# Per-sequence first layernorm and bias add folded into the attention pipeline, per-tile slot hand-over, and a larger expert-block group

A Trainium2 kernel in raw Bass, reviewed for correctness before it was run.

## The reference

~~~python
import numpy as np
import jax
import jax.numpy as jnp
def _softmax(x, axis=-1):
    return jax.nn.softmax(x, axis=axis)
def _gelu(x):
    return jax.nn.gelu(x, approximate=True)
def _silu(x):
    return jax.nn.silu(x)
def _sigmoid(x):
    return jax.nn.sigmoid(x)
def _layernorm(x, axis=-1, eps=1e-05):
    m = jnp.mean(x, axis=axis, keepdims=True)
    v = jnp.var(x, axis=axis, keepdims=True)
    return (x - m) / jnp.sqrt(v + eps)
def _scatter_add(tgt, idx, src, axis=0):
    return tgt.at[idx].add(src)
def _segment_sum(src, seg, n):
    return jax.ops.segment_sum(src, seg, n)
kernel_name = 'mk_seq_preln_d1_jaxref_r8_30298d'
def setup_inputs(seed: int=0):
    np.random.seed(seed)
    _w = jnp.asarray
    def _L0_attn_setup():
        import jax, jax.numpy as jnp
        import numpy as np
        D_MODEL = 128
        N_HEADS = 16
        D_HEAD = D_MODEL // N_HEADS
        B, L = (2, 256)
        key = jax.random.key(seed)
        ks = jax.random.split(key, 9)
        s = 1.0 / np.sqrt(D_MODEL)
        inp = {'x': jax.random.normal(ks[0], (B, L, D_MODEL), dtype=jnp.float32)}
        for i, name in enumerate(['wq', 'wk', 'wv', 'wo']):
            inp[name + '_w'] = jax.random.normal(ks[1 + 2 * i], (D_MODEL, D_MODEL), dtype=jnp.float32) * s
            inp[name + '_b'] = jax.random.normal(ks[2 + 2 * i], (D_MODEL,), dtype=jnp.float32) * 0.01
        return inp
    _L0_attn_in = _L0_attn_setup()
    def _L0_ffn_setup():
        import jax, jax.numpy as jnp
        import numpy as np
        NUM_EXPERTS = 8
        TOP_K = 2
        key = jax.random.key(seed)
        ks = jax.random.split(key, 6)
        B, S, D, H, E = (4, 128, 128, 256, NUM_EXPERTS)
        x = jax.random.normal(ks[0], (B, S, D), dtype=jnp.float32)
        Wg = jax.random.normal(ks[1], (D, E), dtype=jnp.float32) * 0.02
        W1 = jax.random.normal(ks[2], (E, D, H), dtype=jnp.float32) * 0.02
        b1 = jax.random.normal(ks[3], (E, H), dtype=jnp.float32) * 0.02
        W2 = jax.random.normal(ks[4], (E, H, D), dtype=jnp.float32) * 0.02
        b2 = jax.random.normal(ks[5], (E, D), dtype=jnp.float32) * 0.02
        return {'x': x, 'Wg': Wg, 'W1': W1, 'b1': b1, 'W2': W2, 'b2': b2}
    _L0_ffn_in = _L0_ffn_setup()
    _d = {'L0_attn_x': _L0_attn_in['x'], 'L0_attn_wq_w': _L0_attn_in['wq_w'], 'L0_attn_wq_b': _L0_attn_in['wq_b'], 'L0_attn_wk_w': _L0_attn_in['wk_w'], 'L0_attn_wk_b': _L0_attn_in['wk_b'], 'L0_attn_wv_w': _L0_attn_in['wv_w'], 'L0_attn_wv_b': _L0_attn_in['wv_b'], 'L0_attn_wo_w': _L0_attn_in['wo_w'], 'L0_attn_wo_b': _L0_attn_in['wo_b'], 'L0_ffn_Wg': _L0_ffn_in['Wg'], 'L0_ffn_W1': _L0_ffn_in['W1'], 'L0_ffn_b1': _L0_ffn_in['b1'], 'L0_ffn_W2': _L0_ffn_in['W2'], 'L0_ffn_b2': _L0_ffn_in['b2']}
    _x0 = _d['L0_attn_x']
    _d['L0_attn_x'] = jax.random.normal(jax.random.fold_in(jax.random.key(seed), 1), (8, 512, 128), dtype=_x0.dtype)
    del _x0
    return _d
def reference(L0_attn_x, L0_attn_wq_w, L0_attn_wq_b, L0_attn_wk_w, L0_attn_wk_b, L0_attn_wv_w, L0_attn_wv_b, L0_attn_wo_w, L0_attn_wo_b, L0_ffn_Wg, L0_ffn_W1, L0_ffn_b1, L0_ffn_W2, L0_ffn_b2):
    def _L0_attn_ref(x, wq_w, wq_b, wk_w, wk_b, wv_w, wv_b, wo_w, wo_b):
        import jax, jax.numpy as jnp
        import numpy as np
        D_MODEL = 128
        N_HEADS = 16
        D_HEAD = D_MODEL // N_HEADS
        B, L = (2, 256)
        b, l, d = x.shape
        h, dh = (N_HEADS, D_HEAD)
        def proj(w, bias):
            return (jnp.einsum('bld,ed->ble', x, w) + bias).reshape(b, l, h, dh).transpose(0, 2, 1, 3)
        Q, K, V = (proj(wq_w, wq_b), proj(wk_w, wk_b), proj(wv_w, wv_b))
        scores = jnp.einsum('bhld,bhsd->bhls', Q, K)
        causal = jnp.tril(jnp.ones((l, l), dtype=scores.dtype))
        out = jnp.einsum('bhls,bhsd->bhld', scores * causal, V)
        out = out.transpose(0, 2, 1, 3).reshape(b, l, d)
        return jnp.einsum('bld,ed->ble', out, wo_w) + wo_b
    def _L0_ffn_ref(x, Wg, W1, b1, W2, b2):
        import jax, jax.numpy as jnp
        import numpy as np
        NUM_EXPERTS = 8
        TOP_K = 2
        B, S, D = x.shape
        E, _, H = W1.shape
        OUT = W2.shape[2]
        xm = x.reshape(-1, D)
        logits = xm @ Wg
        probs = jax.nn.softmax(logits, axis=-1)
        topk_p, topk_i = jax.lax.top_k(probs, TOP_K)
        flat_e = topk_i.reshape(-1)
        flat_p = topk_p.reshape(-1)
        order = jnp.argsort(flat_e)
        tok_idx = order // TOP_K
        e_sorted = flat_e[order]
        p_sorted = flat_p[order]
        xs = xm[tok_idx]
        y = jnp.zeros((xs.shape[0], OUT), dtype=xs.dtype)
        for e in range(E):
            h = jax.nn.relu(xs @ W1[e] + b1[e])
            ye = h @ W2[e] + b2[e]
            m = (e_sorted == e)[:, None].astype(xs.dtype)
            y = y + m * ye
        y = y * p_sorted[:, None]
        out = jnp.zeros((B * S, OUT), dtype=y.dtype).at[tok_idx].add(y)
        return out.reshape(B, S, OUT)
    x = L0_attn_x
    x = x + _L0_attn_ref(_layernorm(x, axis=-1), L0_attn_wq_w, L0_attn_wq_b, L0_attn_wk_w, L0_attn_wk_b, L0_attn_wv_w, L0_attn_wv_b, L0_attn_wo_w, L0_attn_wo_b)
    x = x + _L0_ffn_ref(_layernorm(x, axis=-1), L0_ffn_Wg, L0_ffn_W1, L0_ffn_b1, L0_ffn_W2, L0_ffn_b2)
    return x
_drawn_inputs = setup_inputs
def setup_inputs(seed=0):
    import zlib
    import numpy as np
    out = dict(_drawn_inputs(seed))
    spreads = {}
    factors = {'L0_attn_wq_b': 5.877,
     'L0_attn_wk_b': 8.0,
     'L0_attn_wv_b': 8.0,
     'L0_attn_wo_b': 200.0,
     'L0_ffn_Wg': 21.42,
     'L0_ffn_W1': 24.238,
     'L0_ffn_b1': 178.831,
     'L0_ffn_W2': 8.0,
     'L0_ffn_b2': 200.0}
    for name, (base, spread) in spreads.items():
        noise = np.random.default_rng([zlib.crc32(name.encode()), seed]).standard_normal(out[name].shape)
        drawn = base * np.exp(spread * noise) if base else spread * noise
        out[name] = jnp.asarray(drawn.astype(out[name].dtype))
    for name, factor in factors.items():
        out[name] = (out[name] * factor).astype(out[name].dtype)
    return out
~~~

## The kernel before

This version passed the check below.

Parts that the change does not touch are left out, as marked.

~~~python
from contextlib import ExitStack
import concourse.bass as bass
from concourse import mybir
ALU = mybir.AluOpType
ACT = mybir.ActivationFunctionType
AX_X = mybir.AxisListType.X
F32 = mybir.dt.float32
BF16 = mybir.dt.bfloat16
I32 = mybir.dt.int32
U32 = mybir.dt.uint32
P = 128
HEADS = 16
DH = P // HEADS
EPS = 1e-5
def wait(eng, sem, value, most=None):
    if isinstance(value, int):
        value = value if most is None else min(value, most)
        if value <= 0:
            return
    eng.wait_ge(sem, value)
def run_slots(eng, stages, n_tiles, group, at_group=None):
    deepest = max(lag for lag, _ in stages)
    first = -(-deepest // group) * group + group
    for s in range(first):
        if at_group and s % group == 0:
            at_group(s // group)
        for lag, stage in stages:
            if s >= lag:
                stage((s - lag) // group, (s - lag) % group)
    with eng.Fori(first // group, n_tiles // group) as i:
        if at_group:
            at_group(i)
        for t in range(group):
            for lag, stage in stages:
                stage(i + (t - lag) // group, (t - lag) % group)
    for s in range(n_tiles, n_tiles + deepest):
        if at_group and s % group == 0:
            at_group(s // group)
        for lag, stage in stages:
            if s - lag < n_tiles:
                stage((s - lag) // group, (s - lag) % group)
def preln_linear_attention_moe(nc, x, w_qkv, b_qkv, b_q, w_o, b_o, w_gate, w1, b1, w2, b2, out):
    B, L, D = x.shape
    E, _, H = w1.shape
    T = L // P
    N = B * T
    TOKENS = N * P
    HC = H // P
    OUTER = D * DH
    K = 2
    ROW = D + 4
    REGION = TOKENS + P
    PAD_BLOCK = E * REGION
    NOWHERE = K * TOKENS
    G = 8
    HIDDEN, OUTPUT = 1, 3
    BLOCKS = -(-((K * TOKENS + E * (P - 1)) // P) // G) * G
    assert D == P and T == 4 and H == HC * P
    with ExitStack() as ctx:
        def sb(name, shape, dt=F32):
            return ctx.enter_context(nc.sbuf_tensor(name, shape, dt))
        def sem(name):
            return ctx.enter_context(nc.semaphore(name))
        dispatched = nc.dram_tensor("dispatched", [PAD_BLOCK + P, ROW], F32, kind="Internal").ap()
        returned = nc.dram_tensor("returned", [K * TOKENS, D], F32, kind="Internal").ap()
        ident = sb("ident", [P, P])
        causal = sb("causal", [P, P])
        earlier = sb("earlier", [P, P], BF16)
        ones = sb("ones", [P, P], BF16)
        headmask = sb("headmask", [P, P])
        eps = sb("eps", [P, 1])
        dest_in = sb("dest_in", [P, T, K])
        dest_from = sb("dest_from", [P, B])
        expert_no = sb("expert_no", [P, E])
        region_of = sb("region_of", [P, E])
        block_no = sb("block_no", [1, BLOCKS])
        block_row = sb("block_row", [1, BLOCKS])
        padding = sb("padding", [P, ROW])
        wqkv_sb = sb("wqkv_sb", [P, 3 * D])
        bqkv_bc = sb("bqkv_bc", [P, 3 * D])
        bq_col = sb("bq_col", [P, 1])
        wo_sb = sb("wo_sb", [P, D])
        bo_bc = sb("bo_bc", [P, D])
        wg_sb = sb("wg_sb", [P, E])
        w1_sb = sb("w1_sb", [P, E * H])
        b1_bc = sb("b1_bc", [P, E * H])
        w2_sb = sb("w2_sb", [P, HC, E * D])
        b2_bc = sb("b2_bc", [P, E * D])
        x_sb = sb("x_sb", [P, N * D])
        x2_sb = sb("x2_sb", [P, N * D])
        stats = sb("stats", [P, N, 6])
        mv = sb("mv", [P, N, 2])
        std = sb("std", [P, N])
        norm = sb("norm", [P, N * 2])
        back = sb("back", [P, N * K * D])
        chosen = sb("chosen", [P, N * K])
# ... lines 97 to 127 left out
        slot_f = sb("slot_f", [P, T, K])
        slot_next = sb("slot_next", [P, T * K], I32)
        slot = sb("slot", [P, T * K], I32)
        cnt_i = sb("cnt_i", [1, E], I32)
        end_row = sb("end_row", [1, E], I32)
# ... lines 133 to 148 left out
        ps = ctx.enter_context(nc.psum_tensor("ps", [P, 8, 512], F32))
# ... lines 150 to 164 left out
        consts, passed = sem("consts"), sem("passed")
        x_in = [sem(f"x_in{b}") for b in range(B)]
        w_att, w_ffn = sem("w_att"), sem("w_ffn")
        stats_raw, stats_done, std_done, rstd_done, norm_done = sem("stats_raw"), sem("stats_done"), sem("std_done"), sem("rstd_done"), sem("norm_done")
        xn_done, T1_done, xnT_done = sem("xn_done"), sem("T1_done"), sem("xnT_done")
        qkv_mm, qT_done, qkv_done = sem("qkv_mm"), sem("qT_done"), sem("qkv_done")
        outer_done, run_done, kv_done, state_done = sem("outer_done"), sem("run_done"), sem("kv_done"), sem("state_done")
        prod_done, o_done, oT_mm, oT_done = sem("prod_done"), sem("o_done"), sem("oT_mm"), sem("oT_done")
        att_mm, xb_done, x2_done = sem("att_mm"), sem("xb_done"), sem("x2_done")
        stats2_raw, stats2_done, std2_done, rstd2_done, norm2_done = (
            sem("stats2_raw"), sem("stats2_done"), sem("std2_done"), sem("rstd2_done"), sem("norm2_done"))
# ... lines 176 to 180 left out
        psum_done, before_done, before_h_done = sem("psum_done"), sem("before_done"), sem("before_h_done")
        place_done, placeof_done, slotf_done, slot_done = sem("place_done"), sem("placeof_done"), sem("slotf_done"), sem("slot_done")
        slots_taken = sem("slots_taken")
        dispatch_done = [sem(f"dispatch_done{t}") for t in range(T)]
        cnt_mm, table_step, end_row_done, table_done, pads_done = sem("cnt_mm"), sem("table_step"), sem("end_row_done"), sem("table_done"), sem("pads_done")
        xt_in = [sem(f"xt_in{t}") for t in range(G)]
        TX_done, xT_done, z_mm, z_done, TH_done, hT_done, y_mm, y_done = (
            sem("TX_done"), sem("xT_done"), sem("z_mm"), sem("z_done"), sem("TH_done"), sem("hT_done"), sem("y_mm"), sem("y_done"))
        dest_done = sem("dest_done")
        return_done = [sem(f"return_done{t}") for t in range(G)]
        back_in = [sem(f"back_in{b}") for b in range(B)]
        first_added, both_added = sem("first_added"), sem("both_added")
        stored = sem("stored")
        def tile(buf, b, t):
            return buf[:, bass.ds((T * b + t) * P, P)]
        def norm_at(buf, b, t, w):
            return buf[:, bass.ds((T * b + t) * 2 + w, 1)]
        def bcast(ap):
            return ap.partition_broadcast(P)
        x_t = x.rearrange("b (t p) d -> b p t d", p=P)
        out_t = out.rearrange("b (t p) d -> b p t d", p=P)
        back_t = returned.rearrange("(b t p k) d -> b p t (k d)", b=B, t=T, k=K)
        N_FILLS = 14
        N_CONSTS = N_FILLS + 11
        block = ctx.enter_context(nc.Block())
        def apart(eng):
            eng.sem_inc(passed, 1)
        def read(engine, numbers, most):
            return nc.values_load_multi_w_load_instructions(
                numbers, engines=[engine], min_val=0, max_val=most,
                skip_runtime_bounds_check_because="the table's steps bound them")[1]
        @block.sync
        def _(sp):
            def load_x(b):
                return sp.dma_start(x_sb[:, b * T * D:(b + 1) * T * D].rearrange("p (t d) -> p t d", t=T), x_t[b])
            for b in range(B):
                load_x(b).then_inc(x_in[b], 16)
            sp.dma_start(wqkv_sb[:, :], w_qkv).then_inc(w_att, 16)
            sp.dma_start(bqkv_bc[:, :], bcast(b_qkv)).then_inc(w_att, 16)
            sp.dma_start(bq_col[:, :], b_q).then_inc(w_att, 16)
            sp.dma_start(wo_sb[:, :], w_o).then_inc(w_att, 16)
            sp.dma_start(bo_bc[:, :], bcast(b_o)).then_inc(w_att, 16)
            sp.dma_start(wg_sb[:, :], w_gate).then_inc(w_att, 16)
            sp.dma_start(w1_sb[:, :].rearrange("d (e h) -> d e h", e=E), w1.rearrange("e d h -> d e h")).then_inc(w_ffn, 16)
            sp.dma_start(b1_bc[:, :], bcast(b1)).then_inc(w_ffn, 16)
            for c in range(HC):
                sp.dma_start(w2_sb[:, c, :].rearrange("p (e d) -> p e d", e=E),
                             w2[:, c * P:(c + 1) * P, :].rearrange("e p d -> p e d")).then_inc(w_ffn, 16)
            sp.dma_start(b2_bc[:, :], bcast(b2)).then_inc(w_ffn, 16)
            sp.wait_ge(consts, N_CONSTS)
            sp.dma_start(dispatched[PAD_BLOCK:PAD_BLOCK + P, :], padding[:, :]).then_inc(pads_done, 16)
            sp.wait_ge(end_row_done, 1)
            for row in read(mybir.EngineType.SP, end_row[0:1, 0:E], PAD_BLOCK):
                sp.dma_start(dispatched[bass.ds(row, P), :], padding[:, :]).then_inc(pads_done, 16)
            sp.wait_ge(table_done, 3)
            sp.wait_ge(pads_done, 16 * (E + 1))
            for t in range(T):
                sp.wait_ge(dispatch_done[t], 16 * B * K)
            def load_block(i, t, row):
                wait(sp, TX_done, G * (i - 1) + t + 1)
                apart(sp)
                wait(sp, return_done[t], 16 * i)
                apart(sp)
                sp.dma_start(xt[:, t, :], dispatched[bass.ds(row, P), :]).then_inc(xt_in[t], 16)
            rows_at = read(mybir.EngineType.SP, row_at[0:1, 0:G], PAD_BLOCK)
            for t in range(G):
                load_block(0, t, rows_at[t])
            with sp.Fori(1, BLOCKS // G) as i:
                rows_at = read(mybir.EngineType.SP, row_at[0:1, bass.ds(G * i, G)], PAD_BLOCK)
                for t in range(G):
                    load_block(i, t, rows_at[t])
            for t in range(G):
                sp.wait_ge(return_done[t], 16 * (BLOCKS // G))
            for b in range(B):
                sp.dma_start(back[:, b * T * K * D:(b + 1) * T * K * D].rearrange("p (t f) -> p t f", t=T),
                             back_t[b]).then_inc(back_in[b], 16)
            for b in range(B):
                sp.wait_ge(both_added, (b + 1) * T)
                sp.dma_start(out_t[b], x2_sb[:, b * T * D:(b + 1) * T * D].rearrange("p (t d) -> p t d", t=T)).then_inc(stored, 16)
            sp.wait_ge(stored, 16 * B)
        @block.gpsimd
        def _(pool):
# ... lines 263 to 266 left out
            pool.memset(headmask[:, :], 1.0).then_inc(consts, 1)
            pool.memset(eps[:, :], EPS).then_inc(consts, 1)
            pool.memset(padding[:, :], 0.0).then_inc(consts, 1)
            pool.memset(picked_before[:, :], 0.0).then_inc(consts, 1)
# ... lines 271 to 275 left out
                      allow_small_or_imprecise_dtypes=True).then_inc(consts, 1)
            pool.iota(dest_in[:, :, :], pattern=[[P * K, T], [1, K]], base=0, channel_multiplier=K,
                      allow_small_or_imprecise_dtypes=True).then_inc(consts, 1)
            pool.iota(dest_from[:, :], pattern=[[T * P * K, B]], base=0, channel_multiplier=0,
                      allow_small_or_imprecise_dtypes=True).then_inc(consts, 1)
            pool.memset(rows[:, :, :, :], 0.0).then_inc(consts, 1)
            pool.wait_ge(consts, N_FILLS)
            pool.affine_select(out=ident[:, :], in_=ident[:, :], compare_op=ALU.not_equal, fill=1.0,
                               base=0, pattern=[[-1, P]], channel_multiplier=1).then_inc(consts, 1)
            pool.affine_select(out=causal[:, :], in_=causal[:, :], compare_op=ALU.is_ge, fill=0.0,
                               base=0, pattern=[[1, P]], channel_multiplier=-1).then_inc(consts, 1)
            pool.affine_select(out=earlier[:, :], in_=earlier[:, :], compare_op=ALU.is_ge, fill=0.0,
                               base=-1, pattern=[[1, P]], channel_multiplier=-1).then_inc(consts, 1)
            hm = headmask[:, :].rearrange("p (h a) -> p h a", h=HEADS)
            pool.affine_select(out=hm, in_=hm, compare_op=ALU.is_ge, fill=0.0,
                               base=0, pattern=[[-DH, HEADS], [0, DH]], channel_multiplier=1).then_inc(consts, 1)
            pool.iota(padding[:, D:ROW].bitcast(I32), pattern=[[0, ROW - D]], base=NOWHERE, channel_multiplier=0).then_inc(consts, 1)
            pool.iota(block_row[:, :], pattern=[[P, BLOCKS]], base=0, channel_multiplier=0,
                      allow_small_or_imprecise_dtypes=True).then_inc(consts, 1)
            pool.memset(one_row[:, :], 1.0).then_inc(consts, 1)
            pool.memset(picked_before_h[:, :], 0.0).then_inc(consts, 1)
            pool.memset(w1_at[:, :], 0).then_inc(consts, 1)
            pool.memset(w2_at[:, :], 0).then_inc(consts, 1)
            pool.wait_ge(consts, N_FILLS + 10)
            pool.affine_select(out=hm, in_=hm, compare_op=ALU.is_ge, fill=0.0,
                               base=DH - 1, pattern=[[DH, HEADS], [0, DH]], channel_multiplier=-1).then_inc(consts, 1)
            def outer_product(b, t):
                g = T * b + t
                wait(pool, qkv_done, g + 1)
                wait(pool, run_done, g + 1 - T)
                k = qkv[:, t, D:2 * D].rearrange("p (h a) -> p h a", h=HEADS).unsqueeze(3).to_broadcast([P, HEADS, DH, DH])
                v = qkv[:, t, 2 * D:3 * D].rearrange("p (h b) -> p h b", h=HEADS).unsqueeze(2).to_broadcast([P, HEADS, DH, DH])
                pool.tensor_tensor(outer[:, t, :].rearrange("p (h a b) -> p h a b", h=HEADS, a=DH), k, v,
                                   ALU.mult).then_inc(outer_done, 1)
            def take_slots(b, t):
                if t:
                    return
                wait(pool, slot_done, b + 1)
                for u in range(T):
                    wait(pool, dispatch_done[u], 16 * K * b)
                apart(pool)
                pool.tensor_copy(slot[:, :], slot_next[:, :]).then_inc(slots_taken, 1)
            def dispatch(b, t):
                wait(pool, slots_taken, b + 1)
                wait(pool, rows_done, K * (T * b + t + 1))
                wait(pool, dest_done, T * b + t + 1)
                apart(pool)
                for k in range(K):
                    pool.indirect_dma_start(
                        out=dispatched[:, :], out_offset=bass.IndirectOffsetOnAxis(ap=slot[:, t * K + k:t * K + k + 1], axis=0),
                        in_=rows[:, t, k, :], in_offset=None).then_inc(dispatch_done[t], 16)
            pool.wait_ge(w_att, 6 * 16)
            pool.wait_ge(consts, N_CONSTS)
            for b in range(B):
                seq = slice(b * T * D, (b + 1) * T * D)
                pool.wait_ge(x_in[b], 16)
                pool.tensor_tensor(x2_sb[:, seq].rearrange("p (t d) -> p t d", t=T), x_sb[:, seq].rearrange("p (t d) -> p t d", t=T),
                                   bo_bc[:, :].unsqueeze(1).to_broadcast([P, T, D]), ALU.add).then_inc(xb_done, 1)
            run_slots(pool, [(0, outer_product), (13, take_slots), (13, dispatch)], N, T)
            def send_back(i, t):
                wait(pool, y_done, G * i + t + 1)
                apart(pool)
                pool.indirect_dma_start(
                    out=returned[:, :], out_offset=bass.IndirectOffsetOnAxis(ap=xt[:, t, D:D + 1].bitcast(I32), axis=0),
                    in_=y_sb[:, t, :], in_offset=None,
                    bounds_check=K * TOKENS - 1, oob_is_err=False).then_inc(return_done[t], 16)
            with pool.Fori(0, BLOCKS // G) as i:
                for t in range(G):
                    send_back(i, t)
        @block.scalar
        def _(act):
            def normalize(b, t):
                g = T * b + t
                wait(act, T1_done, g + 1 - T)
                act.activation(xn[:, t, :], tile(x_sb, b, t), ACT.Identity, bias=norm_at(norm, b, t, 1),
                               scale=norm_at(norm, b, t, 0)).then_inc(xn_done, 1)
            def xnT_out(b, t):
                wait(act, T1_done, T * b + t + 1)
                wait(act, qkv_mm, T * b + t + 1 - T)
                act.activation(xnT[:, t, :], ps_T1, ACT.Identity).then_inc(xnT_done, 1)
            def qT_out(b, t):
                wait(act, qkv_mm, T * b + t + 1)
                wait(act, oT_mm, T * b + t + 1 - T)
                act.activation(qT[:, t, :], ps_qT, ACT.Identity, bias=bq_col[:, 0:1]).then_inc(qT_done, 1)
            def oT_out(b, t):
                wait(act, oT_mm, T * b + t + 1)
                wait(act, att_mm, T * b + t + 1 - T)
                act.activation(oT[:, t, :], ps_oT, ACT.Identity).then_inc(oT_done, 1)
            def deviation2(b, t):
                wait(act, stats2_done, T * b + t + 1)
                wait(act, rstd2_done, T * b + t + 1 - T)
                act.activation(std2[:, t:t + 1], mv2[:, t, 1:2], ACT.Sqrt, bias=eps[:, 0:1]).then_inc(std2_done, 1)
            def normalize2(b, t):
                wait(act, norm2_done, T * b + t + 1)
                wait(act, x2_done, T * b + t + 1)
                wait(act, T2_done, T * b + t + 1 - T)
                act.activation(xn2[:, t, :], tile(x2_sb, b, t), ACT.Identity, bias=norm_at(norm2, b, t, 1),
                               scale=norm_at(norm2, b, t, 0)).then_inc(xn2_done, 1)
            def rows_out(b, t):
                wait(act, dispatch_done[t], 16 * K * b)
                for k in range(K):
                    act.activation(rows[:, t, k, 0:D], tile(x2_sb, b, t), ACT.Identity, bias=norm_at(norm2, b, t, 1),
                                   scale=norm_at(norm2, b, t, 0)).then_inc(rows_done, 1)
            def xn2T_out(b, t):
                wait(act, T2_done, T * b + t + 1)
                wait(act, lg_mm, T * b + t + 1 - T)
                act.activation(xn2T[:, t, :], ps_T2, ACT.Identity).then_inc(xn2T_done, 1)
            def exponentials(b, t):
                if t == T - 1:
                    wait(act, shift_done, b + 1)
                    wait(act, topi_done, T * b)
                    wait(act, gsum_done, b)
                    act.activation(expd[:, :, :], shifted[:, :, :], ACT.Exp).then_inc(exp_done, 1)
            act.wait_ge(consts, N_CONSTS)
            act.wait_ge(stats_done, N)
            act.activation(std[:, :], mv[:, :, 1], ACT.Sqrt, bias=eps[:, 0:1]).then_inc(std_done, 1)
            act.wait_ge(norm_done, 1)
            act.wait_ge(w_att, 6 * 16)
            run_slots(act, [(11, exponentials), (9, normalize2), (2, qT_out), (1, xnT_out), (14, rows_out), (9, xn2T_out),
                            (7, deviation2), (0, normalize), (5, oT_out)], N, T)
            def xT_out(i, t):
                n = G * i + t
                wait(act, TX_done, n + 1)
                wait(act, z_mm, n + 1 - G)
                act.activation(xT[:, t, :], ps_x[t % 2], ACT.Identity).then_inc(xT_done, 1)
            def hT_out(i, t):
                n = G * i + t
                wait(act, TH_done, n + 1)
                wait(act, y_mm, n + 1 - G)
                act.activation(hT[:, t, :, :].rearrange("p c k -> p (c k)"), ps_h[t % 2], ACT.Relu).then_inc(hT_done, 1)
            run_slots(act, [(0, xT_out), (2, hT_out)], BLOCKS, G)
        @block.vector
        def _(dve):
            def qkv_out(b, t):
                g = T * b + t
                wait(dve, qkv_mm, g + 1)
                wait(dve, outer_done, g + 1 - T)
                wait(dve, kv_done, (T - 1) * b)
                dve.tensor_tensor(qkv[:, t, :], ps_qkv, bqkv_bc[:, :], ALU.add).then_inc(qkv_done, 1)
            def state_out(b, t):
                if t == 0:
                    return
                wait(dve, kv_done, (T - 1) * b + t)
                wait(dve, att_mm, T * b + t - 2)
                wait(dve, oT_mm, T * b + t + 1 - T)
                dve.tensor_tensor(state[:, t, :], ps_state, headmask[:, :], ALU.mult).then_inc(state_done, 1)
            def attend(b, t):
                g = T * b + t
                wait(dve, run_done, g + 1)
                wait(dve, o_done, g - 1)
                q = qkv[:, t, 0:D].rearrange("p (h a) -> p h a", h=HEADS).unsqueeze(3).to_broadcast([P, HEADS, DH, DH])
                run = ps_run[t % 2].rearrange("p u f -> p (u f)").rearrange("p (h a b) -> p h a b", h=HEADS, a=DH)
                dve.tensor_tensor(prod[:, t % 2, :].rearrange("p (h a b) -> p h a b", h=HEADS, a=DH), run, q,
                                  ALU.mult).then_inc(prod_done, 1)
            def attend_sum(b, t):
                g = T * b + t
                wait(dve, prod_done, g + 1)
                wait(dve, oT_mm, g + 1 - T)
                dve.tensor_reduce(o_sb[:, t, :].rearrange("p (h b) -> p h b", h=HEADS),
                                  prod[:, t % 2, :].rearrange("p (h a b) -> p h b a", h=HEADS, a=DH),
                                  AX_X, ALU.add).then_inc(o_done, 1)
            def add_residual(b, t):
                g = T * b + t
                wait(dve, att_mm, g + 1)
                dve.tensor_tensor(tile(x2_sb, b, t), ps_att, tile(x2_sb, b, t), ALU.add).then_inc(x2_done, 1)
            def stats2_out(b, t):
                g = T * b + t
                wait(dve, x2_done, g + 1)
                apart(dve)
                dve.bn_stats(stats2[:, t, :], tile(x2_sb, b, t)).then_inc(stats2_raw, 1)
            def mean2_out(b, t):
                g = T * b + t
                wait(dve, stats2_raw, g + 1)
                wait(dve, std2_done, g + 1 - T)
                apart(dve)
                dve.bn_aggr(mv2[:, t, :], stats2[:, t, :]).then_inc(stats2_done, 1)
            def scale2_out(b, t):
                g = T * b + t
                wait(dve, std2_done, g + 1)
                dve.reciprocal(norm_at(norm2, b, t, 0), std2[:, t:t + 1]).then_inc(rstd2_done, 1)
            def shift2_out(b, t):
                g = T * b + t
                wait(dve, rstd2_done, g + 1)
                dve.scalar_tensor_tensor(out=norm_at(norm2, b, t, 1), in0=mv2[:, t, 0:1], scalar=-1.0,
                                         in1=norm_at(norm2, b, t, 0), op0=ALU.mult, op1=ALU.mult).then_inc(norm2_done, 1)
            def destinations(b, t):
                wait(dve, dispatch_done[t], 16 * K * b)
                dve.tensor_scalar(rows[:, t, :, D:D + 1].bitcast(I32), dest_in[:, t, :].unsqueeze(2), dest_from[:, bass.ds(b, 1)], None,
                                  ALU.add).then_inc(dest_done, 1)
            def over_e(ap):
                return ap[:, :].unsqueeze(2).to_broadcast([P, T, E])
            def softmax_start(b, t):
                if t < T - 1:
                    return
                wait(dve, lg_mm, T * (b + 1))
                wait(dve, att_mm, T * b + t + 5, N)
                dve.tensor_reduce(gmax[:, :], ps_lg, AX_X, ALU.max).then_inc(gmax_done, 1)
                wait(dve, gmax_done, b + 1)
                dve.tensor_tensor(shifted[:, :, :], ps_lg, over_e(gmax), ALU.subtract).then_inc(shift_done, 1)
            def softmax_end(b, t):
                if t < T - 1:
                    return
                wait(dve, exp_done, b + 1)
                dve.tensor_reduce(gsum[:, :], expd[:, :, :], AX_X, ALU.add).then_inc(gsum_done, 1)
                for u in range(T):
                    dve.max(top[:, u, :], expd[:, u, :]).then_inc(top_done, 1)
                wait(dve, gsum_done, b + 1)
                dve.reciprocal(grec[:, :], gsum[:, :]).then_inc(grec_done, 1)
                for u in range(T):
                    wait(dve, top_done, T * b + u + 1)
                    apart(dve)
                    dve.max_index(top_i[:, u, :], top[:, u, :], expd[:, u, :]).then_inc(topi_done, 1)
                wait(dve, grec_done, b + 1)
                dve.tensor_tensor(chosen[:, bass.ds(T * b * K, T * K)].rearrange("p (t k) -> p t k", t=T), top[:, :, 0:K],
                                  grec[:, :].unsqueeze(2).to_broadcast([P, T, K]), ALU.mult).then_inc(chosen_done, 1)
                wait(dve, topi_done, T * (b + 1))
                dve.tensor_copy(top_f[:, :, :], top_i[:, :, 0:K]).then_inc(topf_done, 1)
            def count(b, t):
                if t < T - 1:
                    return
                wait(dve, topf_done, b + 1)
                dve.tensor_tensor(pick[:, :, :, :], top_f[:, :, :].unsqueeze(3).to_broadcast([P, T, K, E]),
                                  expert_no[:, :].unsqueeze(1).unsqueeze(1).to_broadcast([P, T, K, E]),
                                  ALU.is_equal).then_inc(pick_done, 1)
                wait(dve, pick_done, b + 1)
                wait(dve, place_mm, b)
                dve.tensor_tensor(picked[:, :, :], pick[:, :, 0, :], pick[:, :, 1, :], ALU.add).then_inc(picked_done, 1)
            def places(b, t):
                if t < T - 1:
                    return
                wait(dve, place_mm, b + 1)
                wait(dve, lg_mm, T * b + t + 3, N)
                wait(dve, att_mm, T * b + t + 7, N)
                dve.tensor_tensor(place[:, :, :], ps_place, region_of[:, :].unsqueeze(1).to_broadcast([P, T, E]),
                                  ALU.add).then_inc(place_done, 1)
                dve.tensor_reduce(picked_sum[:, :], picked[:, :, :].rearrange("p t e -> p e t"), AX_X, ALU.add).then_inc(psum_done, 1)
                wait(dve, place_done, b + 1)
                dve.tensor_tensor(place_of[:, :, :, :], pick[:, :, :, :], place[:, :, :].unsqueeze(2).to_broadcast([P, T, K, E]),
                                  ALU.mult).then_inc(placeof_done, 1)
                wait(dve, psum_done, b + 1)
                dve.tensor_tensor(picked_before[:, :], picked_before[:, :], picked_sum[:, :], ALU.add).then_inc(before_done, 1)
                wait(dve, placeof_done, b + 1)
                dve.tensor_reduce(slot_f[:, :, :], place_of[:, :, :, :], AX_X, ALU.add).then_inc(slotf_done, 1)
                wait(dve, before_done, b + 1)
                dve.tensor_copy(picked_before_h[:, :], picked_before[:, :]).then_inc(before_h_done, 1)
                wait(dve, slotf_done, b + 1)
                wait(dve, slots_taken, b)
                dve.tensor_copy(slot_next[:, :].rearrange("p (t k) -> p t k", t=T), slot_f[:, :, :]).then_inc(slot_done, 1)
            for b in range(B):
                dve.wait_ge(x_in[b], 16)
                for g in range(b * T, (b + 1) * T):
                    dve.bn_stats(stats[:, g, :], x_sb[:, g * D:(g + 1) * D]).then_inc(stats_raw, 1)
                for g in range(b * T, (b + 1) * T):
                    dve.wait_ge(stats_raw, g + 1)
                    dve.bn_aggr(mv[:, g, :], stats[:, g, :]).then_inc(stats_done, 1)
            dve.wait_ge(std_done, 1)
            norm_v = norm[:, :].rearrange("p (g w) -> p g w", w=2)
            dve.reciprocal(norm_v[:, :, 0], std[:, :]).then_inc(rstd_done, 1)
            dve.wait_ge(rstd_done, 1)
            dve.scalar_tensor_tensor(out=norm_v[:, :, 1], in0=mv[:, :, 0], scalar=-1.0, in1=norm_v[:, :, 0],
                                     op0=ALU.mult, op1=ALU.mult).then_inc(norm_done, 1)
            dve.wait_ge(w_att, 6 * 16)
            dve.wait_ge(consts, N_CONSTS)
            dve.wait_ge(xb_done, B)
            run_slots(dve, [(6, scale2_out), (3, attend_sum), (0, qkv_out), (1, state_out), (10, places), (8, softmax_start),
                            (4, add_residual), (6, shift2_out), (9, softmax_end), (9, count), (11, destinations),
                            (4, stats2_out), (2, attend), (4, mean2_out)], N, T)
            steps = 0
            def step(ins):
                nonlocal steps
                steps += 1
                ins.then_inc(table_step, 1)
                dve.wait_ge(table_step, steps)
            dve.wait_ge(cnt_mm, 1)
            dve.tensor_tensor(end_row[:, :], ps_cnt, region_of[0:1, :], ALU.add).then_inc(end_row_done, 1)
            step(dve.tensor_scalar(cnt_i[:, :], ps_cnt, float(P - 1), None, ALU.add))
            step(dve.tensor_scalar(cnt_i[:, :], cnt_i[:, :], P.bit_length() - 1, None, ALU.arith_shift_right))
            step(dve.tensor_copy(n_blocks[:, :], cnt_i[:, :]))
            step(dve.tensor_tensor_scan(end_block[:, :], one_row[:, :], n_blocks[:, :], 0.0, ALU.mult, ALU.add))
            dve.tensor_tensor(past[:, :, :], block_no[:, :].unsqueeze(2).to_broadcast([1, BLOCKS, E]),
                              end_block[:, :].unsqueeze(1).to_broadcast([1, BLOCKS, E]), ALU.is_ge).then_inc(table_step, 1)
            dve.tensor_scalar(jump[:, :], n_blocks[:, :], -float(P), float(REGION), ALU.mult, ALU.add).then_inc(table_step, 1)
            steps += 1
            dve.wait_ge(table_step, steps)
            dve.tensor_reduce(expert_f[:, :], past[:, :, :], AX_X, ALU.add).then_inc(table_step, 1)
            steps += 1
            dve.wait_ge(table_step, steps)
            dve.tensor_tensor(skipped[:, :, :], past[:, :, :], jump[:, :].unsqueeze(1).to_broadcast([1, BLOCKS, E]),
                              ALU.mult).then_inc(table_step, 1)
            steps += 1
            dve.wait_ge(table_step, steps)
            dve.tensor_scalar(w1_at[:, HIDDEN:HIDDEN + BLOCKS], expert_f[:, :], float(E - 1), float(H), ALU.min, ALU.mult).then_inc(table_done, 1)
            dve.tensor_scalar(w2_at[:, OUTPUT:OUTPUT + BLOCKS], expert_f[:, :], float(E - 1), float(D), ALU.min, ALU.mult).then_inc(table_done, 1)
            steps += 1
            dve.wait_ge(table_step, steps)
            step(dve.tensor_reduce(row_f[:, :], skipped[:, :, :], AX_X, ALU.add))
            step(dve.tensor_tensor(row_f[:, :], row_f[:, :], block_row[:, :], ALU.add))
            dve.tensor_scalar(row_at[:, :], row_f[:, :], float(PAD_BLOCK), None, ALU.min).then_inc(table_done, 1)
            dve.wait_ge(table_done, 2)
            dve.wait_ge(w_ffn, (3 + HC) * 16)
            at = {}
            def experts_of_group(i):
# ... lines 578 to 584 left out
            def y_out(i, t):
# ... lines 586 to 588 left out
                dve.tensor_tensor(y_sb[:, t, :], ps_y[t % 2], b2_bc[:, bass.ds(at[OUTPUT][(t + OUTPUT) % G], D)], ALU.add).then_inc(y_done, 1)
            run_slots(dve, [(HIDDEN, z_out), (OUTPUT, y_out)], BLOCKS, G, experts_of_group)
            for b in range(B):
                dve.wait_ge(back_in[b], 16)
                for k in range(K):
                    for t in range(T):
# ... lines 595 to 598 left out
                        dve.scalar_tensor_tensor(out=dst, in0=back[:, (g * K + k) * D:(g * K + k + 1) * D],
                                                 scalar=chosen[:, g * K + k:g * K + k + 1], in1=dst,
                                                 op0=ALU.mult, op1=ALU.add).then_inc(both_added if k else first_added, 1)
        @block.tensor
        def _(pe):
# ... lines 604 to 623 left out
            def sum_state(b, t):
                if t == 0:
                    return
                wait(pe, qkv_done, T * b + t)
                wait(pe, state_done, (T - 1) * b + t - 1)
# ... lines 629 to 663 left out
            def rank(b, t):
                if t < T - 1:
                    return
                wait(pe, picked_done, b + 1)
                wait(pe, x2_done, T * b + t + 6, N)
# ... lines 669 to 678 left out
            pe.wait_ge(w_att, 6 * 16)
            run_slots(pe, [(1, project), (0, transpose1), (2, sum_state), (9, gate), (11, rank), (5, project_out),
                           (8, transpose2), (3, running_sums), (4, o_transposed)], N, T)
            pe.wait_ge(before_h_done, B)
# ... lines 683 to 706 left out
            def output(i, t):
# ... lines 708 to 712 left out
                mm.then_inc(y_mm, 1)
            run_slots(pe, [(0, transpose_x), (HIDDEN, hidden), (2, transpose_h), (OUTPUT, output)], BLOCKS, G, experts_of_group)
_OUT = (8, 512, 128)
def kernel(L0_attn_x, L0_attn_wq_w, L0_attn_wq_b, L0_attn_wk_w, L0_attn_wk_b, L0_attn_wv_w, L0_attn_wv_b,
# ... lines 717 to 735 left out
    args = {name: nc.dram_tensor(name, a.shape, mybir.dt.from_np(a.dtype), kind="ExternalInput").ap()
            for name, a in arrays.items()}
    out = nc.dram_tensor("out", _OUT, F32, kind="ExternalOutput").ap()
    preln_linear_attention_moe(nc, out=out, **args)
    result = run_bass_kernel_spmd(nc, [arrays], core_ids=[0])
    return result.results[0]["out"]
~~~

## The change

The change shortens the start-up of the kernel. The first layernorm's statistics, deviation and scale, and the residual bias add, are no longer finished for all eight sequences before the pipeline starts; a new `at_slot` hook in `run_slots` spreads them over the first slots, and the input loads are reordered so the attention weights arrive early. Dispatch slots are handed over tile by tile instead of once per sequence. The expert phase now runs in groups of 12 blocks, so its loops take fewer trips.

~~~diff
--- before.py
+++ after.py
@@ -17,17 +17,19 @@
         value = value if most is None else min(value, most)
         if value <= 0:
             return
     eng.wait_ge(sem, value)
-def run_slots(eng, stages, n_tiles, group, at_group=None):
+def run_slots(eng, stages, n_tiles, group, at_group=None, at_slot=None):
     deepest = max(lag for lag, _ in stages)
     first = -(-deepest // group) * group + group
     for s in range(first):
         if at_group and s % group == 0:
             at_group(s // group)
         for lag, stage in stages:
             if s >= lag:
                 stage((s - lag) // group, (s - lag) % group)
+        if at_slot:
+            at_slot(s)
     with eng.Fori(first // group, n_tiles // group) as i:
         if at_group:
             at_group(i)
         for t in range(group):
@@ -51,9 +53,9 @@
     ROW = D + 4
     REGION = TOKENS + P
     PAD_BLOCK = E * REGION
     NOWHERE = K * TOKENS
-    G = 8
+    G = 12
     HIDDEN, OUTPUT = 1, 3
     BLOCKS = -(-((K * TOKENS + E * (P - 1)) // P) // G) * G
     assert D == P and T == 4 and H == HC * P
     with ExitStack() as ctx:
@@ -212,16 +214,17 @@
         @block.sync
         def _(sp):
             def load_x(b):
                 return sp.dma_start(x_sb[:, b * T * D:(b + 1) * T * D].rearrange("p (t d) -> p t d", t=T), x_t[b])
-            for b in range(B):
-                load_x(b).then_inc(x_in[b], 16)
+            load_x(0).then_inc(x_in[0], 16)
             sp.dma_start(wqkv_sb[:, :], w_qkv).then_inc(w_att, 16)
             sp.dma_start(bqkv_bc[:, :], bcast(b_qkv)).then_inc(w_att, 16)
             sp.dma_start(bq_col[:, :], b_q).then_inc(w_att, 16)
             sp.dma_start(wo_sb[:, :], w_o).then_inc(w_att, 16)
             sp.dma_start(bo_bc[:, :], bcast(b_o)).then_inc(w_att, 16)
             sp.dma_start(wg_sb[:, :], w_gate).then_inc(w_att, 16)
+            for b in range(1, B):
+                load_x(b).then_inc(x_in[b], 16)
             sp.dma_start(w1_sb[:, :].rearrange("d (e h) -> d e h", e=E), w1.rearrange("e d h -> d e h")).then_inc(w_ffn, 16)
             sp.dma_start(b1_bc[:, :], bcast(b1)).then_inc(w_ffn, 16)
             for c in range(HC):
                 sp.dma_start(w2_sb[:, c, :].rearrange("p (e d) -> p e d", e=E),
@@ -307,17 +310,14 @@
                 v = qkv[:, t, 2 * D:3 * D].rearrange("p (h b) -> p h b", h=HEADS).unsqueeze(2).to_broadcast([P, HEADS, DH, DH])
                 pool.tensor_tensor(outer[:, t, :].rearrange("p (h a b) -> p h a b", h=HEADS, a=DH), k, v,
                                    ALU.mult).then_inc(outer_done, 1)
             def take_slots(b, t):
-                if t:
-                    return
                 wait(pool, slot_done, b + 1)
-                for u in range(T):
-                    wait(pool, dispatch_done[u], 16 * K * b)
+                wait(pool, dispatch_done[t], 16 * K * b)
                 apart(pool)
-                pool.tensor_copy(slot[:, :], slot_next[:, :]).then_inc(slots_taken, 1)
+                pool.tensor_copy(slot[:, t * K:(t + 1) * K], slot_next[:, t * K:(t + 1) * K]).then_inc(slots_taken, 1)
             def dispatch(b, t):
-                wait(pool, slots_taken, b + 1)
+                wait(pool, slots_taken, T * b + t + 1)
                 wait(pool, rows_done, K * (T * b + t + 1))
                 wait(pool, dest_done, T * b + t + 1)
                 apart(pool)
                 for k in range(K):
@@ -325,14 +325,16 @@
                         out=dispatched[:, :], out_offset=bass.IndirectOffsetOnAxis(ap=slot[:, t * K + k:t * K + k + 1], axis=0),
                         in_=rows[:, t, k, :], in_offset=None).then_inc(dispatch_done[t], 16)
             pool.wait_ge(w_att, 6 * 16)
             pool.wait_ge(consts, N_CONSTS)
-            for b in range(B):
+            def add_bias(b):
+                if b >= B:
+                    return
                 seq = slice(b * T * D, (b + 1) * T * D)
                 pool.wait_ge(x_in[b], 16)
                 pool.tensor_tensor(x2_sb[:, seq].rearrange("p (t d) -> p t d", t=T), x_sb[:, seq].rearrange("p (t d) -> p t d", t=T),
                                    bo_bc[:, :].unsqueeze(1).to_broadcast([P, T, D]), ALU.add).then_inc(xb_done, 1)
-            run_slots(pool, [(0, outer_product), (13, take_slots), (13, dispatch)], N, T)
+            run_slots(pool, [(0, outer_product), (13, take_slots), (13, dispatch)], N, T, at_slot=add_bias)
             def send_back(i, t):
                 wait(pool, y_done, G * i + t + 1)
                 apart(pool)
                 pool.indirect_dma_start(
@@ -345,8 +347,9 @@
         @block.scalar
         def _(act):
             def normalize(b, t):
                 g = T * b + t
+                wait(act, norm_done, b + 1)
                 wait(act, T1_done, g + 1 - T)
                 act.activation(xn[:, t, :], tile(x_sb, b, t), ACT.Identity, bias=norm_at(norm, b, t, 1),
                                scale=norm_at(norm, b, t, 0)).then_inc(xn_done, 1)
             def xnT_out(b, t):
@@ -386,14 +389,17 @@
                     wait(act, topi_done, T * b)
                     wait(act, gsum_done, b)
                     act.activation(expd[:, :, :], shifted[:, :, :], ACT.Exp).then_inc(exp_done, 1)
             act.wait_ge(consts, N_CONSTS)
-            act.wait_ge(stats_done, N)
-            act.activation(std[:, :], mv[:, :, 1], ACT.Sqrt, bias=eps[:, 0:1]).then_inc(std_done, 1)
-            act.wait_ge(norm_done, 1)
+            def deviation1(b):
+                if b < B:
+                    act.wait_ge(stats_done, T * (b + 1))
+                    act.activation(std[:, b * T:(b + 1) * T], mv[:, b * T:(b + 1) * T, 1], ACT.Sqrt, bias=eps[:, 0:1]).then_inc(std_done, 1)
+            deviation1(0)
+            deviation1(1)
             act.wait_ge(w_att, 6 * 16)
             run_slots(act, [(11, exponentials), (9, normalize2), (2, qT_out), (1, xnT_out), (14, rows_out), (9, xn2T_out),
-                            (7, deviation2), (0, normalize), (5, oT_out)], N, T)
+                            (7, deviation2), (0, normalize), (5, oT_out)], N, T, at_slot=lambda s: deviation1(s + 2))
             def xT_out(i, t):
                 n = G * i + t
                 wait(act, TX_done, n + 1)
                 wait(act, z_mm, n + 1 - G)
@@ -436,8 +442,9 @@
                                   AX_X, ALU.add).then_inc(o_done, 1)
             def add_residual(b, t):
                 g = T * b + t
                 wait(dve, att_mm, g + 1)
+                wait(dve, xb_done, b + 1)
                 dve.tensor_tensor(tile(x2_sb, b, t), ps_att, tile(x2_sb, b, t), ALU.add).then_inc(x2_done, 1)
             def stats2_out(b, t):
                 g = T * b + t
                 wait(dve, x2_done, g + 1)
@@ -518,29 +525,37 @@
                 dve.tensor_reduce(slot_f[:, :, :], place_of[:, :, :, :], AX_X, ALU.add).then_inc(slotf_done, 1)
                 wait(dve, before_done, b + 1)
                 dve.tensor_copy(picked_before_h[:, :], picked_before[:, :]).then_inc(before_h_done, 1)
                 wait(dve, slotf_done, b + 1)
-                wait(dve, slots_taken, b)
+                wait(dve, slots_taken, T * b)
                 dve.tensor_copy(slot_next[:, :].rearrange("p (t k) -> p t k", t=T), slot_f[:, :, :]).then_inc(slot_done, 1)
-            for b in range(B):
+            def mean1_out(b):
                 dve.wait_ge(x_in[b], 16)
                 for g in range(b * T, (b + 1) * T):
                     dve.bn_stats(stats[:, g, :], x_sb[:, g * D:(g + 1) * D]).then_inc(stats_raw, 1)
                 for g in range(b * T, (b + 1) * T):
                     dve.wait_ge(stats_raw, g + 1)
                     dve.bn_aggr(mv[:, g, :], stats[:, g, :]).then_inc(stats_done, 1)
-            dve.wait_ge(std_done, 1)
-            norm_v = norm[:, :].rearrange("p (g w) -> p g w", w=2)
-            dve.reciprocal(norm_v[:, :, 0], std[:, :]).then_inc(rstd_done, 1)
-            dve.wait_ge(rstd_done, 1)
-            dve.scalar_tensor_tensor(out=norm_v[:, :, 1], in0=mv[:, :, 0], scalar=-1.0, in1=norm_v[:, :, 0],
-                                     op0=ALU.mult, op1=ALU.mult).then_inc(norm_done, 1)
+            def scale1_out(b):
+                norm_v = norm[:, b * T * 2:(b + 1) * T * 2].rearrange("p (g w) -> p g w", w=2)
+                dve.wait_ge(std_done, b + 1)
+                dve.reciprocal(norm_v[:, :, 0], std[:, b * T:(b + 1) * T]).then_inc(rstd_done, 1)
+                dve.wait_ge(rstd_done, b + 1)
+                dve.scalar_tensor_tensor(out=norm_v[:, :, 1], in0=mv[:, b * T:(b + 1) * T, 0], scalar=-1.0, in1=norm_v[:, :, 0],
+                                         op0=ALU.mult, op1=ALU.mult).then_inc(norm_done, 1)
+            def normalize_ahead(s):
+                if 0 < s < B:
+                    scale1_out(s)
+                if s + 2 < B:
+                    mean1_out(s + 2)
+            for b in range(2):
+                mean1_out(b)
+            scale1_out(0)
             dve.wait_ge(w_att, 6 * 16)
             dve.wait_ge(consts, N_CONSTS)
-            dve.wait_ge(xb_done, B)
             run_slots(dve, [(6, scale2_out), (3, attend_sum), (0, qkv_out), (1, state_out), (10, places), (8, softmax_start),
                             (4, add_residual), (6, shift2_out), (9, softmax_end), (9, count), (11, destinations),
-                            (4, stats2_out), (2, attend), (4, mean2_out)], N, T)
+                            (4, stats2_out), (2, attend), (4, mean2_out)], N, T, at_slot=normalize_ahead)
             steps = 0
             def step(ins):
                 nonlocal steps
                 steps += 1
~~~

## The check

The check is the build for the chip, then a run in the instruction-level simulator with its race detector on. The run must end, and the outputs must be finite and agree with the reference within bounds. The ways it can end:

A. it passes
B. a data race: two accesses to the same memory (SBUF, PSUM or DRAM) that nothing orders, a PSUM bank conflict among them
C. a semaphore race: a wait that different increments can meet, or an increment or clear that is not ordered with a wait and can change what the wait sees
D. deadlock or hang: instructions wait on each other for ever, whether the build finds the cycle, the simulator stops, or the run times out
E. NaN or inf turns up in an output or on the way
F. wrong values: finite, but they differ from the reference by more than the check allows
G. a read of memory that was never written or still holds another tile's data, or an access out of bounds
H. the build refuses the kernel: no space, an operand or instruction that the hardware rules do not allow, or a check of the builder such as low-precision accumulation
I. the chip stops the program with an error

## The review, before the run

**Sizes.** B=8, T=4, N=32. `BLOCKS` is 72 for G=8 and for G=12, and 72/12 = 6 trips. G stays even, so `ps_x[t % 2]` and `ps_h[t % 2]` keep their alternation. `first` is 24 for the expert phase and the loop runs 2 to 6.

SBUF: the five G-sized buffers (`xt`, `xT`, z, `hT`, `y_sb`) grow by about 14 KiB. Estimating the hidden allocations from their uses gives about 201 KiB in total. The Trainium skill's SBUF page puts usable space near 208 KiB, so it fits, not by much. Register pressure rises with 12 row loads on SP, and perhaps 24 expert offsets on DVE and PE. This cannot be closed from the visible lines.

**Slot hand-over.** `slots_taken` now rises four times per sequence. `dispatch` waits for `T * b + t + 1`, and `places` waits for `T * b` before rewriting `slot_next`. Each `slot` part is rewritten only after `wait(pool, dispatch_done[t], 16 * K * b)`. The counts agree. `places(b)` at DVE slot 4b+13 needs pool slot 4b+12, which does not need that DVE slot. Safe.

**Bias add.** `add_bias(b)` ends pool slot b. `add_residual` now has `wait(dve, xb_done, b + 1)` and first needs it at DVE slot 4b+4. Safe.

**Norm data.** `normalize` waits `norm_done >= b + 1`. `scale1_out` waits `std_done >= b + 1`, which also covers the `bn_aggr` of that sequence, because ACT waited on `stats_done`. The slices of `mv`, `std` and `norm` are disjoint per sequence. No race.

**Coverage of the hooks.** The prologues have 20 slots on pool and ACT and 16 on DVE, so every b up to 7 is reached in program order.

**Order of the hooks across engines: the least trustworthy place.** A slot number means a different point of a tile's life on each engine. DVE has `(0, qkv_out)`, ACT has `(1, xnT_out)` and PE has `(1, project)`. Trace slot 0:

- DVE runs `mean1_out(0)` and `mean1_out(1)`, so `stats_done` = 8. After `scale1_out(0)`, `norm_done` = 1.
- DVE slot 0 runs `qkv_out(0,0)` first: `wait(dve, qkv_mm, g + 1)`, that is `qkv_mm >= 1`. Only after that stage does `normalize_ahead(0)` call `mean1_out(2)`, which would bring `stats_done` to 12.
- ACT runs `deviation1(0)` and `deviation1(1)`, which need 4 and 8 and are met. Slot 0 runs `normalize(0,0)`. Then `at_slot=lambda s: deviation1(s + 2)` calls `deviation1(2)`: `act.wait_ge(stats_done, T * (b + 1))`, that is 12. ACT stands there with `stats_done` = 8.
- PE slot 0 runs `transpose1(0,0)`. PE slot 1 runs `project(0,0)`, which multiplies the transposed normalized tile. Its body is not shown, but it must wait for `xnT_done`, which only `xnT_out` raises. `xnT_out(0,0)` is in ACT slot 1, after the blocked `deviation1(2)`.

The cycle is ACT waiting for `stats_done` 12 from DVE, DVE waiting for `qkv_mm` 1 from PE, and PE waiting for `xnT_done` 1 from ACT. No other instruction raises any of the three. Pool is stuck too, in `outer_product(0,0)` on `qkv_done`. Timing cannot open this: each engine is in program order.

The old code could not meet it, since all statistics preceded the pipeline. Making ACT's deviation lag DVE's statistics by at least one more slot, or running the hook before DVE's stages, would break the cycle.

**Numerics.** The per-sequence formulas match the old whole-tensor ones.

Chances: A 3%, B 1%, C 1%, D 90%, E 0%, F 0%, G 1%, H 4%, I 0%.

Forecast: D.

## The result

The version deadlocked.

~~~text
DeadlockException: Deadlock detected!
simulate(): machine quiescent with 47 timeline(s) still parked — deadlock:
  core 0 I-1065: parked on SemWait { wait: SyncWait { sync_type: semaphore, id: 113, ant_name: Some("stats_done"), wait_mode: sem_ge_imm, wait_value: Some(12), wait_reg: None }, receive_overhead_ns: 8 }
  core 0 I-1067: parked on DeviceAcquire { device: Engine { engine: Activation, component: WAIT_STAGE }, role: OTHER, parts: DeviceParts { mask: 65535, mode: 0 } }
  core 0 I-1069: parked on DeviceAcquire { device: Engine { engine: Activation, component: WAIT_STAGE }, role: OTHER, parts: DeviceParts { mask: 65535, mode: 0 } }
  core 0 I-1071: parked on DeviceAcquire { device: Engine { engine: Activation, component: WAIT_STAGE }, role: OTHER, parts: DeviceParts { mask: 65535, mode: 0 } }
  core 0 I-1073: parked on DeviceAcquire { device: Engine { engine: Activation, component: WAIT_STAGE }, role: OTHER, parts: DeviceParts { mask: 65535, mode: 0 } }
  core 0 I-1075: parked on DeviceAcquire { device: Engine { engine: Activation, component: WAIT_STAGE }, role: OTHER, parts: DeviceParts { mask: 65535, mode: 0 } }
  core 0 I-1077: parked on DeviceAcquire { device: Engine { engine: Activation, component: WAIT_STAGE }, role: OTHER, parts: DeviceParts { mask: 65535, mode: 0 } }
  core 0 I-1079: parked on DeviceAcquire { device: Engine { engine: Activation, component: WAIT_STAGE }, role: OTHER, parts: DeviceParts { mask: 65535, mode: 0 } }
  core 0 I-1081: parked on DeviceAcquire { device: Engine { engine: Activation, component: WAIT_STAGE }, role: OTHER, parts: DeviceParts { mask: 65535, mode: 0 } }
  core 0 I-1089: parked on DeviceAcquire { device: Engine { engine: Activation, component: ISSUE_QUEUE }, role: OTHER, parts: DeviceParts { mask: 65535, mode: 0 } }
  core 0 I-2253: parked on SemWait { wait: SyncWait { sync_type: semaphore, id: 120, ant_name: Some("qkv_mm"), wait_mode: sem_ge_imm, wait_value: Some(1), wait_reg: None }, receive_overhead_ns: 7 }
  core 0 I-2255: parked on DeviceAcquire { device: Engine { engine: DVE, component: WAIT_STAGE }, role: OTHER, parts: DeviceParts { mask: 65535, mode: 0 } }
  core 0 I-2256: parked on DeviceAcquire { device: Engine { engine: DVE, component: WAIT_STAGE }, role: OTHER, parts: DeviceParts { mask: 65535, mode: 0 } }
  core 0 I-2257: parked on DeviceAcquire { device: Engine { engine: DVE, component: WAIT_STAGE }, role: OTHER, parts: DeviceParts { mask: 65535, mode: 0 } }
  core 0 I-2258: parked on DeviceAcquire { dev
~~~

## The repair

A later version passed the same check. Against the failing version:

~~~diff
--- before.py
+++ after.py
@@ -389,22 +389,21 @@
                     wait(act, topi_done, T * b)
                     wait(act, gsum_done, b)
                     act.activation(expd[:, :, :], shifted[:, :, :], ACT.Exp).then_inc(exp_done, 1)
             act.wait_ge(consts, N_CONSTS)
             def deviation1(b):
                 if b < B:
                     act.wait_ge(stats_done, T * (b + 1))
                     act.activation(std[:, b * T:(b + 1) * T], mv[:, b * T:(b + 1) * T, 1], ACT.Sqrt, bias=eps[:, 0:1]).then_inc(std_done, 1)
             deviation1(0)
-            deviation1(1)
             act.wait_ge(w_att, 6 * 16)
             run_slots(act, [(11, exponentials), (9, normalize2), (2, qT_out), (1, xnT_out), (14, rows_out), (9, xn2T_out),
-                            (7, deviation2), (0, normalize), (5, oT_out)], N, T, at_slot=lambda s: deviation1(s + 2))
+                            (7, deviation2), (0, normalize), (5, oT_out)], N, T, at_slot=lambda s: deviation1(s) if s else None)
             def xT_out(i, t):
                 n = G * i + t
                 wait(act, TX_done, n + 1)
                 wait(act, z_mm, n + 1 - G)
                 act.activation(xT[:, t, :], ps_x[t % 2], ACT.Identity).then_inc(xT_done, 1)
             def hT_out(i, t):
                 n = G * i + t
                 wait(act, TH_done, n + 1)
                 wait(act, y_mm, n + 1 - G)
@@ -541,21 +540,21 @@
                 dve.reciprocal(norm_v[:, :, 0], std[:, b * T:(b + 1) * T]).then_inc(rstd_done, 1)
                 dve.wait_ge(rstd_done, b + 1)
                 dve.scalar_tensor_tensor(out=norm_v[:, :, 1], in0=mv[:, b * T:(b + 1) * T, 0], scalar=-1.0, in1=norm_v[:, :, 0],
                                          op0=ALU.mult, op1=ALU.mult).then_inc(norm_done, 1)
             def normalize_ahead(s):
                 if 0 < s < B:
                     scale1_out(s)
                 if s + 2 < B:
                     mean1_out(s + 2)
-            for b in range(2):
-                mean1_out(b)
+            mean1_out(0)
             scale1_out(0)
+            mean1_out(1)
             dve.wait_ge(w_att, 6 * 16)
             dve.wait_ge(consts, N_CONSTS)
             run_slots(dve, [(6, scale2_out), (3, attend_sum), (0, qkv_out), (1, state_out), (10, places), (8, softmax_start),
                             (4, add_residual), (6, shift2_out), (9, softmax_end), (9, count), (11, destinations),
                             (4, stats2_out), (2, attend), (4, mean2_out)], N, T, at_slot=normalize_ahead)
             steps = 0
             def step(ins):
                 nonlocal steps
                 steps += 1
~~~

## Which parts matter

Each of these was run through the same check:

- only the part of the repair at lines 398 to 401 (from `deviation1(1)`) of the failing version: passed the check
- only the part of the repair at lines 550 to 553 (from `for b in range(2):`) of the failing version: deadlocked, as before

## Why

**Code order on ACT.** Before the slots come `deviation1(0)` and `deviation1(1)`, which need `stats_done` 4 and 8. Slot 0 runs `normalize(0,0)` and then the hook `at_slot=lambda s: deviation1(s + 2)`, which calls `deviation1(2)`. Its wait is `act.wait_ge(stats_done, T * (b + 1))`, with T = 4 and b = 2, so 12. `xnT_out(0,0)` has lag 1 and stands in slot 1, after that wait.

**Code order on DVE.** Before the slots come `mean1_out(0)`, `mean1_out(1)` and `scale1_out(0)`, which leave `stats_done` at 8. Slot 0 runs `qkv_out(0,0)`, which waits for `qkv_mm` 1. The hook `normalize_ahead(0)` follows the stages, and only its `mean1_out(2)` brings `stats_done` to 12.

**Code order on PE.** `transpose1(0,0)` is in slot 0 and `project(0,0)` in slot 1. The body of `project` is left out. By its place in the pipeline it reads the transposed normalized tile and raises `qkv_mm`.

**The cycle.** ACT waits for `stats_done` 12, which stands on DVE behind the wait for `qkv_mm` 1. DVE waits for `qkv_mm` 1, which PE raises in `project(0,0)`. PE needs `xnT_out(0,0)`, which stands on ACT behind the wait for 12.

The message shows two of the three links: I-1065 parked on `stats_done` with `wait_value: Some(12)`, and I-2253 parked on `qkv_mm` with `wait_value: Some(1)`. In the code as printed only `deviation1(2)` waits for 12. The ACT and DVE rows on `DeviceAcquire` are instructions queued behind these waits. The message is cut before any PE row, so the third link is inferred.

The fault is not special to slot 0. At the end of ACT slot s the hook needs `mean1_out(s+2)`, which ends DVE slot s. That slot holds `qkv_out` of tile s, which needs `xnT_out` of tile s in ACT slot s+1. The cycle is there for every s up to 5, and s = 0 meets it first.

**The repair.** The part at lines 398 to 401 passed alone. It drops the early `deviation1(1)` and makes the hook `deviation1(s) if s else None`. ACT slot s now needs `mean1_out(s)`, which ends DVE slot s-2. That slot's `qkv_out` needs `xnT_out` of tile s-2, already issued in ACT slot s-1. For s = 1 the needed 8 is reached before DVE's slots begin.

The other direction is sound too. `scale1_out(s)` stands in the hook at the end of DVE slot s and needs `deviation1(s)` at the end of ACT slot s. That slot needs nothing later from DVE.

This is a cure: the waits and their values stay, and only ACT's place in the order moves. Dropping the early `deviation1(1)` belongs to it, because the shifted hook calls `deviation1(1)` itself at s = 1. The early call was not a cause; its wait for 8 was met.

The part at lines 550 to 553 deadlocked alone. It puts `scale1_out(0)` ahead of `mean1_out(1)`, but `stats_done` still stands at 8 when slot 0 begins. It lets the first scale come earlier and has no part in the deadlock.

The larger `G`, the per-tile slot hand-over, the load order and `add_bias` are unchanged in the version that passed, so none of them breaks this check.

A smaller shift should also do: keep the early `deviation1(1)` out and call `deviation1(s + 1)` in the hook. Slot s would then need DVE slot s-1, which needs `xnT_out` of tile s-1, earlier in ACT slot s. Not run.

## On a chip

It would hang on a chip as well, since the three waits form a cycle that no timing opens; this was not run there. The Trainium skill's PSUM page calls the ScalarE and VectorE queues strict FIFO, so neither engine could step past its wait, and its page on debugging hangs lists an unsatisfiable set of semaphore waits as a cause of hangs.

## The review in hindsight

The review named the fault, the letter and both parked values before the run. The step that decided it was to notice that "A slot number means a different point of a tile's life on each engine" and then to write out slot 0 on ACT, DVE and PE in program order, with the hook placed after the stages. That gave `stats_done` = 8 against a wait for 12, and the message shows that wait.

The link through PE was an inference, since the body of `project` is left out; the review said so. The first cure it proposed, more lag for ACT's deviation, is the kind of change that passed. Its second, running the hook before DVE's stages, was not run.

It worked slot 0 only and did not say that the same cycle recurs at later slots. That matters to a repair, because computing sequence 2's statistics before the slots, with every later `mean1_out` left in its slot, would only have moved the stop to slot 1.

## What to carry to other kernels

When set-up work is moved from before a software pipeline into hooks inside it, write out each engine's program order for the first slots, with the hook's exact place before or after the stages. Stages of one tile sit in different slots on different engines, so a hook that looks two sequences ahead on two engines can still wait on work that lies behind its own next slot. Check the wait for a general slot s, not only the first, and move the waiter by whole slots until everything it needs depends only on work that comes before the waiter in its own engine's order; then check in the same way whatever waits on the waiter. Reordering work that comes before the loop does not open a cycle made of waits inside the loop if the count at the loop's entry stays the same; the second partial run is an example.
